# A change to a kernel

A Trainium2 kernel in Tile for eight cores. Each change is traced through the code before it is run; then its result is given, and at the end why.

## The inputs

From the reference program:

~~~python
kernel_name = 'mk_xattn_ffn_d1_seqx_r4_fa5268'
~~~

The reference program's inputs, by name, type and shape, before any split over the cores:

~~~text
x: bfloat16 [16, 512, 256]
ctx_768: bfloat16 [16, 1601, 192]
L0_xattn_Wq: bfloat16 [256, 256]
L0_xattn_Wk: bfloat16 [192, 256]
L0_xattn_Wv: bfloat16 [192, 256]
L0_xattn_Wo: bfloat16 [256, 256]
L0_xattn_bo: bfloat16 [256]
L0_ffn_w_gate: bfloat16 [704, 256]
L0_ffn_w_up: bfloat16 [704, 256]
L0_ffn_w_down: bfloat16 [256, 704]
~~~

## The kernel

This version passes the check below.

~~~python
from concourse import mybir
import concourse.bass as bass
from concourse.masks import make_identity
A = mybir.AluOpType
AF = mybir.ActivationFunctionType
AX = mybir.AxisListType
F32 = mybir.dt.float32
BF = mybir.dt.bfloat16
I32 = mybir.dt.int32
PSUM = bass.MemoryType.PSUM
B = 2
N = 512
M = 1601
NCH = 13
MT = 65
D = 256
C = 192
FF = 704
def input_shard_spec():
    core = ("core_a", "core_b", "hbm")
    return {"x": (core, None, None), "ctx_768": (core, None, None)}
class Kern:
    def __init__(self, tc, ins, outs):
        self.tc, self.nc, self.ins, self.out = tc, tc.nc, ins, outs[0]
    def quant(self, src, P, F, dst, pre, pool_tt):
        nc, w = self.nc, self.work
        nb = F // 16
        blk = lambda ap: ap.rearrange("p (b k) -> p b k", k=16)
        bc = lambda ap: ap.unsqueeze(2).to_broadcast([P, nb, 16])
        tt = nc.gpsimd.tensor_tensor if pool_tt else nc.vector.tensor_tensor
        am = w.tile([P, nb], F32, name="q_am", tag="q_am")
        sc = w.tile([P, nb], F32, name="q_sc", tag="q_sc")
        r = w.tile([P, nb], F32, name="q_r", tag="q_r")
        v = w.tile([P, F], F32, name="q_v", tag="q_v")
        e = w.tile([P, F], I32, name="q_e", tag="q_e", bufs=1)
        m = w.tile([P, F], BF, name="q_m", tag="q_m")
        t = w.tile([P, F], BF, name="q_t", tag="q_t")
        q = w.tile([P, F], BF, name="q_q", tag="q_q")
        nc.vector.tensor_reduce(out=am[:], in_=blk(src), axis=AX.X, op=A.max, apply_absolute_value=True)
        nc.vector.tensor_scalar(out=sc[:], in0=am[:], scalar1=pre / 6.0, scalar2=1e-12, op0=A.mult, op1=A.max)
        nc.vector.reciprocal(out=r[:], in_=sc[:])
        nc.vector.tensor_scalar(out=r[:], in0=r[:], scalar1=pre * (1.0 - 2.0 ** -20), scalar2=None, op0=A.mult)
        tt(out=blk(v[:]), in0=blk(src), in1=bc(r[:]), op=A.mult)
        nc.vector.tensor_scalar(out=e[:], in0=v[:].bitcast(I32), scalar1=0x7F800000, scalar2=None, op0=A.bitwise_and)
        nc.vector.tensor_scalar(out=m[:], in0=e[:].bitcast(F32), scalar1=1.0, scalar2=96.0, op0=A.max, op1=A.mult)
        tt(out=t[:], in0=v[:], in1=m[:], op=A.add)
        tt(out=q[:], in0=t[:], in1=m[:], op=A.subtract)
        tt(out=blk(dst), in0=blk(q[:]), in1=bc(sc[:]), op=A.mult)
    def consts(self):
        nc, k = self.nc, self.keep
        self.ident_b = k.tile([128, 128], BF, name="ident_b")
        self.ident_f = k.tile([128, 128], F32, name="ident_f")
        make_identity(nc, self.ident_b[:])
        make_identity(nc, self.ident_f[:])
        self.mhalf = k.tile([128, 4], F32, name="mhalf")
        nc.gpsimd.memset(self.mhalf[:], -0.5)
    def load(self):
        nc, k, ins = self.nc, self.keep, self.ins
        self.xs, self.cs = [], []
        for b in range(B):
            self.xs.append(k.tile([128, 4, D], BF, name=f"xs{b}"))
            self.cs.append(k.tile([128, NCH, C], BF, name=f"cs{b}"))
        self.wq_r = k.tile([128, 2, D], BF, name="wq_r")
        self.wk_r = k.tile([128, 2, D], BF, name="wk_r")
        self.wv = k.tile([128, 2, D], BF, name="wv")
        self.wo = k.tile([128, 2, D], BF, name="wo")
        self.bo = k.tile([128, D], BF, name="bo")
        def ld_x(b, eng):
            eng.dma_start(out=self.xs[b][:], in_=ins["x"][b].rearrange("(t p) d -> p t d", p=128))
        def ld_c(b, eng, eng2):
            src = ins["ctx_768"][b][0:1536].rearrange("(p c) k -> p c k", c=12)
            for i, e in ((0, eng), (1, eng2)):
                e.dma_start(out=self.cs[b][:, 6 * i:6 * i + 6, :], in_=src[:, 6 * i:6 * i + 6, :])
            eng2.dma_start(out=self.cs[b][0:MT, 12, :], in_=ins["ctx_768"][b][1536:M])
        ld_x(0, nc.sync)
        ld_c(0, nc.scalar, nc.sync)
        nc.scalar.dma_start(out=self.wk_r[:, 0, :], in_=ins["L0_xattn_Wk"][0:128])
        nc.scalar.dma_start(out=self.wk_r[0:64, 1, :], in_=ins["L0_xattn_Wk"][128:C])
        nc.sync.dma_start(out=self.wq_r[:], in_=ins["L0_xattn_Wq"][:, :].rearrange("(k p) e -> p k e", p=128))
        nc.scalar.dma_start(out=self.wv[:, 0, :], in_=ins["L0_xattn_Wv"][0:128])
        nc.scalar.dma_start(out=self.wv[0:64, 1, :], in_=ins["L0_xattn_Wv"][128:C])
        ld_x(1, nc.sync)
        ld_c(1, nc.sync, nc.sync)
        nc.sync.dma_start(out=self.wo[:], in_=ins["L0_xattn_Wo"][:, :].rearrange("(k p) e -> p k e", p=128))
        nc.sync.dma_start(out=self.bo[:], in_=ins["L0_xattn_bo"][:].unsqueeze(0).to_broadcast([128, D]))
        self.wg_r = k.tile([128, 6, D], BF, name="wg_r")
        self.wu_r = k.tile([128, 6, D], BF, name="wu_r")
        self.wd_r = k.tile([128, 2, FF], BF, name="wd_r")
        for t, nm in ((self.wg_r, "L0_ffn_w_gate"), (self.wu_r, "L0_ffn_w_up")):
            nc.sync.dma_start(out=t[:, 0:5, :], in_=ins[nm][0:640].rearrange("(i p) k -> p i k", p=128))
            nc.sync.dma_start(out=t[0:64, 5, :], in_=ins[nm][640:FF])
        nc.sync.dma_start(out=self.wd_r[:], in_=ins["L0_ffn_w_down"][:, :].rearrange("(i p) k -> p i k", p=128))
    def pads(self):
        nc, k = self.nc, self.keep
        self.wq = k.tile([128, 2, 16, 32], BF, name="wq")
        self.wk = k.tile([128, 2, 16, 32], BF, name="wk")
        nc.vector.memset(self.wk[:], 0.0)
        nc.vector.memset(self.wq[:], 0.0)
        nc.vector.tensor_copy(out=self.wk[:, 0, :, 0:16], in_=self.wk_r[:, 0, :].rearrange("p (h d) -> p h d", d=16))
        nc.vector.tensor_copy(out=self.wk[0:64, 1, :, 0:16], in_=self.wk_r[0:64, 1, :].rearrange("p (h d) -> p h d", d=16))
        for i in range(2):
            nc.vector.tensor_scalar(out=self.wq[:, i, :, 0:16], in0=self.wq_r[:, i, :].rearrange("p (h d) -> p h d", d=16),
                                    scalar1=0.25, scalar2=None, op0=A.mult)
        self.va = [k.tile([128, NCH, 16, 32], BF, name=f"va{b}") for b in range(B)]
        for b in range(B):
            nc.gpsimd.memset(self.va[b][:], 0.0)
            nc.gpsimd.memset(self.va[b][:, :, :, 16:17], 1.0)
    def ln(self, src, P, T, dst, tag):
        nc, w = self.nc, self.work
        st = w.tile([128, T, 6], F32, name="ln_st" + tag, tag="ln_st" + tag)
        mv = w.tile([128, T, 2], F32, name="ln_mv" + tag, tag="ln_mv" + tag)
        rs = w.tile([128, T], F32, name="ln_rs" + tag, tag="ln_rs" + tag)
        for t in range(T):
            nc.vector.bn_stats(out=st[:, t, :], in_=src(t))
        for t in range(T):
            nc.vector.bn_aggr(out=mv[:, t, :], in_=st[:, t, :])
        nc.vector.tensor_scalar(out=rs[:], in0=mv[:, :, 1], scalar1=1e-5, scalar2=None, op0=A.add)
        nc.gpsimd.tensor_tensor(out=rs[:], in0=rs[:], in1=self.mhalf[:, 0:T], op=A.pow)
        for t in range(T):
            nc.vector.tensor_scalar(out=dst(t), in0=src(t), scalar1=mv[:, t, 0:1], scalar2=rs[:, t:t + 1],
                                    op0=A.subtract, op1=A.mult)
    def evict(self, out, in_, i):
        if i % 2 and self.startup:
            self.nc.scalar.copy(out=out, in_=in_)
        else:
            self.nc.vector.tensor_copy(out=out, in_=in_)
    def ps_m(self, shape, dt):
        return self.psm.tile(shape, dt, name="pm", tag="m")
    def ps_big(self, shape, dt):
        return self.pss.tile(shape, dt, name="psb", tag="s")
    def prep(self, b):
        nc, k, w = self.nc, self.keep, self.work
        self.startup = b == 0
        xn = w.tile([128, 4, D], BF, name="xn", tag="xn", bufs=1)
        xT = w.tile([128, 2, N], BF, name="xT", tag="xT", bufs=1)
        self.ln(lambda t: self.xs[b][:, t, :], 128, 4, lambda t: xn[:, t, :], "1")
        cT0 = w.tile([128, M], BF, name="cT0", tag="cT0", bufs=1)
        cT1 = w.tile([64, M], BF, name="cT1", tag="cT1", bufs=1)
        n = 0
        for part, (dst, w0, pw) in enumerate(((cT0, 0, 128), (cT1, 128, 64))):
            for c0 in range(0, NCH, 8):
                cc = list(range(c0, min(NCH, c0 + 8)))
                ps = self.ps_m([128, 1024], BF)
                tot = 0
                for c in cc:
                    mm = 128 if c < 12 else MT
                    nc.tensor.transpose(ps[0:pw, (c - c0) * 128:(c - c0) * 128 + mm], self.cs[b][0:mm, c, w0:w0 + pw],
                                        self.ident_b[0:mm, 0:mm])
                    tot += mm
                self.evict(dst[0:pw, c0 * 128:c0 * 128 + tot], ps[0:pw, 0:tot], n)
                n += 1
        for kk in range(2):
            ps = self.ps_m([128, 1024], BF)
            for t in range(4):
                nc.tensor.transpose(ps[:, t * 128:(t + 1) * 128], xn[:, t, kk * 128:(kk + 1) * 128], self.ident_b[:])
            self.evict(xT[:, kk, :], ps[:, 0:N], n)
            n += 1
        self.kT[b], self.qT[b] = [], []
        for g in range(4):
            kt = k.tile([128, NCH * 128], BF, name=f"kT{b}{g}")
            nc.gpsimd.memset(kt[:, M:NCH * 128], 0.0)
            qt = k.tile([128, N], BF, name=f"qT{b}{g}")
            self.kT[b].append(kt)
            self.qT[b].append(qt)
            ps = self.ps_m([128, N], F32)
            for kk in range(2):
                nc.tensor.matmul(ps[:], lhsT=self.wq[:, kk, 4 * g:4 * g + 4, :], rhs=xT[:, kk, :], start=kk == 0, stop=kk == 1)
            self.evict(qt[:], ps[:], n)
            n += 1
            for m0 in range(0, M, 512):
                mm = min(512, M - m0)
                ps = self.ps_m([128, 512], F32)
                nc.tensor.matmul(ps[:, 0:mm], lhsT=self.wk[:, 0, 4 * g:4 * g + 4, :], rhs=cT0[:, m0:m0 + mm], start=True, stop=False)
                nc.tensor.matmul(ps[:, 0:mm], lhsT=self.wk[0:64, 1, 4 * g:4 * g + 4, :], rhs=cT1[:, m0:m0 + mm], start=False, stop=True)
                self.evict(kt[:, m0:m0 + mm], ps[:, 0:mm], n)
                n += 1
            if g == 0:
                for c in range(NCH):
                    mm = 128 if c < 12 else MT
                    ps = self.ps_m([128, 512], F32)
                    nc.tensor.matmul(ps[0:mm, 0:D], lhsT=cT0[:, c * 128:c * 128 + mm], rhs=self.wv[:, 0, :], start=True, stop=False)
                    nc.tensor.matmul(ps[0:mm, 0:D], lhsT=cT1[:, c * 128:c * 128 + mm], rhs=self.wv[0:64, 1, :], start=False, stop=True)
                    self.evict(self.va[b][0:mm, c, :, 0:16], ps[0:mm, 0:D].rearrange("p (h d) -> p h d", d=16), n)
                    n += 1
    def attn(self, b, after_group):
        nc, w = self.nc, self.work
        blocks = [(g, c, j) for g in range(4) for c in range(NCH) for j in range(4)]
        o = {}
        for u0 in range(0, len(blocks), 3):
            bl = blocks[u0:u0 + 3]
            s = self.pss.tile([128, 1536], F32, name="s", tag="s")
            p = self.pp.tile([128, 1536], BF, name="p", tag="p")
            for i, (g, c, j) in enumerate(bl):
                r = slice(32 * j, 32 * j + 32)
                nc.tensor.matmul(s[:, i * 512:(i + 1) * 512], lhsT=self.kT[b][g][r, c * 128:c * 128 + 128],
                                 rhs=self.qT[b][g][r, :], start=True, stop=True)
            pr = 128 if any(c < 12 for _, c, _ in bl) else MT
            nc.scalar.activation(out=p[0:pr, 0:512 * len(bl)], in_=s[0:pr, 0:512 * len(bl)], func=AF.Exp)
            done = []
            for i, (g, c, j) in enumerate(bl):
                mm = 128 if c < 12 else MT
                if g not in o:
                    o[g] = self.pso.tile([128, 512], F32, name="o", tag="o")
                nc.tensor.matmul(o[g][32 * j:32 * j + 32, :], lhsT=self.va[b][0:mm, c, 4 * g + j, :],
                                 rhs=p[0:mm, i * 512:(i + 1) * 512], start=c == 0, stop=c == NCH - 1)
                if c == NCH - 1 and j == 3:
                    done.append(g)
            for g in done:
                self.norm(b, g, o[g])
                after_group(g)
    def norm(self, b, g, o):
        nc, w = self.nc, self.work
        os = w.tile([128, 512], F32, name="os", tag="os", bufs=1)
        nc.vector.tensor_copy(out=os[:], in_=o[:])
        ps = self.ps_m([128, 512], F32)
        for t in range(4):
            nc.tensor.transpose(ps[:, t * 128:(t + 1) * 128], os[:, t * 128:(t + 1) * 128], self.ident_f[:])
        v = ps[:].rearrange("p (t h e) -> p t h e", t=4, h=4)
        rc = w.tile([128, 4, 4], F32, name="rc", tag="rc")
        nc.vector.reciprocal(out=rc[:], in_=v[:, :, :, 16])
        for t in range(4):
            nc.vector.tensor_tensor(out=self.on[b][:, t, 64 * g:64 * g + 64].rearrange("p (h d) -> p h d", d=16), in0=v[:, t, :, 0:16],
                                    in1=rc[:, t, :].unsqueeze(2).to_broadcast([128, 4, 16]), op=A.mult)
    def weights(self):
        nc, k, w = self.nc, self.keep, self.work
        self.wgT = k.tile([128, 2, FF], BF, name="wgT")
        self.wuT = k.tile([128, 2, FF], BF, name="wuT")
        self.wdT = k.tile([128, 6, D], BF, name="wdT")
        for src, dst in ((self.wg_r, self.wgT), (self.wu_r, self.wuT)):
            wq = src
            for i0, ni, P in ((0, 2, 128), (2, 2, 128), (4, 1, 128), (5, 1, 64)):
                self.quant(src[0:P, i0:i0 + ni, :].rearrange("p i k -> p (i k)"), P, ni * D,
                           wq[0:P, i0:i0 + ni, :].rearrange("p i k -> p (i k)"), 1.0, True)
            for kk in range(2):
                ps = self.ps_m([128, 1024], BF)
                for i in range(6):
                    P = 128 if i < 5 else 64
                    nc.tensor.transpose(ps[:, i * 128:i * 128 + P], wq[0:P, i, kk * 128:(kk + 1) * 128], self.ident_b[0:P, 0:P])
                nc.vector.tensor_copy(out=dst[:, kk, :], in_=ps[:, 0:FF])
        wq = self.wd_r
        for i in range(2):
            self.quant(self.wd_r[:, i, :], 128, FF, wq[:, i, :], 1.0, True)
        for c0, nch in ((0, 4), (4, 2)):
            ps = self.ps_m([128, 1024], BF)
            for c in range(c0, c0 + nch):
                P = 128 if c < 5 else 64
                for i in range(2):
                    nc.tensor.transpose(ps[0:P, (c - c0) * 256 + i * 128:(c - c0) * 256 + i * 128 + 128], wq[:, i, c * 128:c * 128 + P],
                                        self.ident_b[:])
            for c in range(c0, c0 + nch):
                P = 128 if c < 5 else 64
                nc.vector.tensor_copy(out=self.wdT[0:P, c, :], in_=ps[0:P, (c - c0) * 256:(c - c0) * 256 + 256])
    def ffn(self, b, t):
        nc, w = self.nc, self.work
        psb = self.ps_m([128, 1024], BF)
        for kk in range(2):
            nc.tensor.transpose(psb[:, kk * 128:(kk + 1) * 128], self.on[b][:, t, kk * 128:(kk + 1) * 128], self.ident_b[:])
        oT = w.tile([128, 2, 128], BF, name="oT", tag="oT")
        nc.vector.tensor_copy(out=oT[:].rearrange("p k n -> p (k n)"), in_=psb[:, 0:256])
        xb = w.tile([128, D], F32, name="xb", tag="xb")
        nc.gpsimd.tensor_tensor(out=xb[:], in0=self.xs[b][:, t, :], in1=self.bo[:], op=A.add)
        ps = self.ps_m([128, 512], F32)
        for kk in range(2):
            nc.tensor.matmul(ps[:, 0:D], lhsT=oT[:, kk, :], rhs=self.wo[:, kk, :], start=kk == 0, stop=kk == 1)
        x1 = w.tile([128, D], F32, name="x1", tag="x1")
        nc.vector.tensor_tensor(out=x1[:], in0=ps[:, 0:D], in1=xb[:], op=A.add)
        h0 = w.tile([128, D], F32, name="h0", tag="h0")
        self.ln(lambda _: x1[:], 128, 1, lambda _: h0[:], "2")
        hq = w.tile([128, D], BF, name="hq", tag="hq")
        self.quant(h0[:], 128, D, hq[:], 1.0, False)
        psb = self.ps_m([128, 1024], BF)
        for kk in range(2):
            nc.tensor.transpose(psb[:, kk * 128:(kk + 1) * 128], hq[:, kk * 128:(kk + 1) * 128], self.ident_b[:])
        hT = w.tile([128, 2, 128], BF, name="hT", tag="hT")
        nc.vector.tensor_copy(out=hT[:].rearrange("p k n -> p (k n)"), in_=psb[:, 0:256])
        h2 = w.tile([128, FF], F32, name="h2", tag="h2")
        for f0 in range(0, FF, 256):
            fw = min(256, FF - f0)
            ps = self.ps_m([128, 512], F32)
            for o0, wT in ((0, self.wgT), (256, self.wuT)):
                for kk in range(2):
                    nc.tensor.matmul(ps[:, o0:o0 + fw], lhsT=hT[:, kk, :], rhs=wT[:, kk, f0:f0 + fw], start=kk == 0, stop=kk == 1)
            th = w.tile([128, 256], F32, name="th", tag="th")
            nc.scalar.activation(out=th[:, 0:fw], in_=ps[:, 0:fw], func=AF.Tanh, scale=0.5)
            w1 = w.tile([128, 256], F32, name="w1", tag="w1")
            nc.vector.scalar_tensor_tensor(out=w1[:, 0:fw], in0=th[:, 0:fw], scalar=1.0, in1=ps[:, 0:fw], op0=A.add, op1=A.mult)
            nc.vector.tensor_tensor(out=h2[:, f0:f0 + fw], in0=w1[:, 0:fw], in1=ps[:, 256:256 + fw], op=A.mult)
        gq = w.tile([128, FF], BF, name="gq", tag="gq")
        self.quant(h2[:], 128, FF, gq[:], 0.5, False)
        psb = self.ps_m([128, 1024], BF)
        gT = w.tile([128, 6, 128], BF, name="gT", tag="gT", bufs=1)
        for i in range(6):
            P = 128 if i < 5 else 64
            nc.tensor.transpose(psb[0:P, i * 128:(i + 1) * 128], gq[:, i * 128:i * 128 + P], self.ident_b[:])
        nc.vector.tensor_copy(out=gT[:, 0:5, :].rearrange("p i n -> p (i n)"), in_=psb[:, 0:640])
        nc.vector.tensor_copy(out=gT[0:64, 5, :], in_=psb[0:64, 640:768])
        ps = self.ps_m([128, 512], F32)
        for i in range(6):
            P = 128 if i < 5 else 64
            nc.tensor.matmul(ps[:, 0:D], lhsT=gT[0:P, i, :], rhs=self.wdT[0:P, i, :], start=i == 0, stop=i == 5)
        nc.vector.tensor_tensor(out=self.mine[b][:, t, :], in0=ps[:, 0:D], in1=x1[:], op=A.add)
    def gather(self, b):
        nc, tc = self.nc, self.tc
        mine, every = self.mine[b], self.every[b]
        with tc.collective(replica_groups=[list(range(8))], shared_outs=[every[:]], sems=1) as cc:
            (recv,) = cc.sems
            cc.remote_dma_broadcast_einops(every[:], mine[:].rearrange("p t d -> p (t d)"), remote_sem=recv, repeat="R p f -> S p R f")
            cc.wait_inc(recv, 16, acquire=[every[:]])
        ov = self.out[:, :, :].rearrange("(r b) (t p) d -> b p r t d", b=B, p=128)[b]
        ev = every[:].rearrange("p r (t d) -> p r t d", t=4)
        for r in range(8):
            (nc.sync if r % 2 else nc.scalar).dma_start(out=ov[:, r], in_=ev[:, r])
    def run(self):
        tc = self.tc
        with (
            tc.tile_pool(name="keep", bufs=1) as self.keep,
            tc.tile_pool(name="work", bufs=2) as self.work,
            tc.tile_pool(name="pp", bufs=3) as self.pp,
            tc.tile_pool(name="pss", bufs=2, space=PSUM) as self.pss,
            tc.tile_pool(name="pso", bufs=1, space=PSUM) as self.pso,
            tc.tile_pool(name="psm", bufs=1, space=PSUM) as self.psm,
        ):
            k = self.keep
            self.kT, self.qT = {}, {}
            self.mine = [k.tile([128, 4, D], BF, name=f"mine{b}") for b in range(B)]
            self.on = [k.tile([128, 4, D], BF, name=f"on{b}") for b in range(B)]
            self.every = [k.tile([128, 8, 4 * D], BF, name=f"every{b}") for b in range(B)]
            self.load()
            self.consts()
            self.pads()
            self.prep(0)
            self.startup = False
            def ag0(g):
                if g == 0:
                    self.prep(1)
                if g == 1:
                    self.weights()
            def ag1(g):
                self.ffn(0, g)
            self.attn(0, ag0)
            self.attn(1, ag1)
            self.gather(0)
            for t in range(4):
                self.ffn(1, t)
            self.gather(1)
def kernel(tc, ins, outs):
    Kern(tc, ins, outs).run()
~~~

## The check

Each version is built for the chip and then run in the instruction-level simulator with its race detector on. The run must end, and the outputs must be finite and agree with the reference within bounds. A version can fail by a data race, a semaphore race, a deadlock, NaN or inf, wrong values, a read of memory that it has not written, or a refusal by the build. The simulator fills memory that was never written with NaN and refuses most reads of bytes that still belong to an earlier tile. Tile gives a tile its slot at its first write; tiles of one tag take their slots in the order in which the code first writes them, while other ready work may be reordered; a deadlock over slots is found when the kernel is built. The race detector takes semaphore waits and drains, with what follows from them, as order. Queue order serves between TensorE's matmuls and transposes, except in the row-tile case below; on another engine it does not order a compute instruction's write after an earlier compute instruction's read, whatever the distance. It also counts as data races, when nothing orders them, two engines on one PSUM bank and 32-partition quadrant, reads included; two matmuls from different row tiles of one tiling mode into one bank and quadrant; and two Pool instructions in which different Q7 cores both read or both write the same 16 partitions, the cores being counted from each operand's start partition. A wait on an engine's compute instruction covers its earlier compute instructions. Most reads of SBUF or PSUM bytes last written under another tensor's name are refused, padding included.

## Change 1, to the kernel above

~~~diff
--- before.py
+++ after.py
@@ -101,9 +101,8 @@
         for i in range(2):
             nc.vector.tensor_scalar(out=self.wq[:, i, :, 0:16], in0=self.wq_r[:, i, :].rearrange("p (h d) -> p h d", d=16),
                                     scalar1=0.25, scalar2=None, op0=A.mult)
-        self.va = [k.tile([128, NCH, 16, 32], BF, name=f"va{b}") for b in range(B)]
+        self.va = [k.tile([128, NCH, 16, 17], BF, name=f"va{b}") for b in range(B)]
         for b in range(B):
-            nc.gpsimd.memset(self.va[b][:], 0.0)
             nc.gpsimd.memset(self.va[b][:, :, :, 16:17], 1.0)
     def ln(self, src, P, T, dst, tag):
         nc, w = self.nc, self.work
@@ -119,137 +118,168 @@
         for t in range(T):
             nc.vector.tensor_scalar(out=dst(t), in0=src(t), scalar1=mv[:, t, 0:1], scalar2=rs[:, t:t + 1],
                                     op0=A.subtract, op1=A.mult)
-    def evict(self, out, in_, i):
-        if i % 2 and self.startup:
+    def evict(self, out, in_):
+        self.ev += 1
+        if self.ev % 2 and self.startup:
             self.nc.scalar.copy(out=out, in_=in_)
         else:
             self.nc.vector.tensor_copy(out=out, in_=in_)
     def ps_m(self, shape, dt):
-        return self.psm.tile(shape, dt, name="pm", tag="m")
-    def ps_big(self, shape, dt):
-        return self.pss.tile(shape, dt, name="psb", tag="s")
-    def prep(self, b):
-        nc, k, w = self.nc, self.keep, self.work
-        self.startup = b == 0
-        xn = w.tile([128, 4, D], BF, name="xn", tag="xn", bufs=1)
-        xT = w.tile([128, 2, N], BF, name="xT", tag="xT", bufs=1)
-        self.ln(lambda t: self.xs[b][:, t, :], 128, 4, lambda t: xn[:, t, :], "1")
-        cT0 = w.tile([128, M], BF, name="cT0", tag="cT0", bufs=1)
-        cT1 = w.tile([64, M], BF, name="cT1", tag="cT1", bufs=1)
-        n = 0
+        return self.psm_cur.tile(shape, dt, name="pm", tag="m")
+    def ctx_T(self, b):
+        nc, k = self.nc, self.keep
+        cT0, cT1 = self.cT[b] = (self.work.tile([128, M], BF, name="cT0", tag="cT0", bufs=1),
+                                 self.work.tile([64, M], BF, name="cT1", tag="cT1", bufs=1))
         for part, (dst, w0, pw) in enumerate(((cT0, 0, 128), (cT1, 128, 64))):
             for c0 in range(0, NCH, 8):
-                cc = list(range(c0, min(NCH, c0 + 8)))
                 ps = self.ps_m([128, 1024], BF)
                 tot = 0
-                for c in cc:
+                for c in range(c0, min(NCH, c0 + 8)):
                     mm = 128 if c < 12 else MT
                     nc.tensor.transpose(ps[0:pw, (c - c0) * 128:(c - c0) * 128 + mm], self.cs[b][0:mm, c, w0:w0 + pw],
                                         self.ident_b[0:mm, 0:mm])
                     tot += mm
-                self.evict(dst[0:pw, c0 * 128:c0 * 128 + tot], ps[0:pw, 0:tot], n)
-                n += 1
+                self.evict(dst[0:pw, c0 * 128:c0 * 128 + tot], ps[0:pw, 0:tot])
+                yield
+    def x_T(self, b):
+        nc, w = self.nc, self.work
+        xn = w.tile([128, 4, D], BF, name="xn", tag="xn", bufs=1)
+        self.xT[b] = w.tile([128, 2, N], BF, name="xT", tag="xT", bufs=1)
+        self.ln(lambda t: self.xs[b][:, t, :], 128, 4, lambda t: xn[:, t, :], "1")
+        yield
+        ps = self.ps_m([128, 1024], BF)
         for kk in range(2):
-            ps = self.ps_m([128, 1024], BF)
             for t in range(4):
-                nc.tensor.transpose(ps[:, t * 128:(t + 1) * 128], xn[:, t, kk * 128:(kk + 1) * 128], self.ident_b[:])
-            self.evict(xT[:, kk, :], ps[:, 0:N], n)
-            n += 1
-        self.kT[b], self.qT[b] = [], []
-        for g in range(4):
-            kt = k.tile([128, NCH * 128], BF, name=f"kT{b}{g}")
-            nc.gpsimd.memset(kt[:, M:NCH * 128], 0.0)
-            qt = k.tile([128, N], BF, name=f"qT{b}{g}")
-            self.kT[b].append(kt)
-            self.qT[b].append(qt)
-            ps = self.ps_m([128, N], F32)
-            for kk in range(2):
-                nc.tensor.matmul(ps[:], lhsT=self.wq[:, kk, 4 * g:4 * g + 4, :], rhs=xT[:, kk, :], start=kk == 0, stop=kk == 1)
-            self.evict(qt[:], ps[:], n)
-            n += 1
-            for m0 in range(0, M, 512):
-                mm = min(512, M - m0)
-                ps = self.ps_m([128, 512], F32)
-                nc.tensor.matmul(ps[:, 0:mm], lhsT=self.wk[:, 0, 4 * g:4 * g + 4, :], rhs=cT0[:, m0:m0 + mm], start=True, stop=False)
-                nc.tensor.matmul(ps[:, 0:mm], lhsT=self.wk[0:64, 1, 4 * g:4 * g + 4, :], rhs=cT1[:, m0:m0 + mm], start=False, stop=True)
-                self.evict(kt[:, m0:m0 + mm], ps[:, 0:mm], n)
-                n += 1
-            if g == 0:
-                for c in range(NCH):
-                    mm = 128 if c < 12 else MT
-                    ps = self.ps_m([128, 512], F32)
-                    nc.tensor.matmul(ps[0:mm, 0:D], lhsT=cT0[:, c * 128:c * 128 + mm], rhs=self.wv[:, 0, :], start=True, stop=False)
-                    nc.tensor.matmul(ps[0:mm, 0:D], lhsT=cT1[:, c * 128:c * 128 + mm], rhs=self.wv[0:64, 1, :], start=False, stop=True)
-                    self.evict(self.va[b][0:mm, c, :, 0:16], ps[0:mm, 0:D].rearrange("p (h d) -> p h d", d=16), n)
-                    n += 1
-    def attn(self, b, after_group):
-        nc, w = self.nc, self.work
-        blocks = [(g, c, j) for g in range(4) for c in range(NCH) for j in range(4)]
-        o = {}
-        for u0 in range(0, len(blocks), 3):
-            bl = blocks[u0:u0 + 3]
-            s = self.pss.tile([128, 1536], F32, name="s", tag="s")
-            p = self.pp.tile([128, 1536], BF, name="p", tag="p")
-            for i, (g, c, j) in enumerate(bl):
-                r = slice(32 * j, 32 * j + 32)
-                nc.tensor.matmul(s[:, i * 512:(i + 1) * 512], lhsT=self.kT[b][g][r, c * 128:c * 128 + 128],
-                                 rhs=self.qT[b][g][r, :], start=True, stop=True)
-            pr = 128 if any(c < 12 for _, c, _ in bl) else MT
-            nc.scalar.activation(out=p[0:pr, 0:512 * len(bl)], in_=s[0:pr, 0:512 * len(bl)], func=AF.Exp)
-            done = []
-            for i, (g, c, j) in enumerate(bl):
+                nc.tensor.transpose(ps[:, kk * 512 + t * 128:kk * 512 + (t + 1) * 128], xn[:, t, kk * 128:(kk + 1) * 128], self.ident_b[:])
+        self.evict(self.xT[b][:].rearrange("p k n -> p (k n)"), ps[:])
+        yield
+    def qk(self, b, g):
+        nc, k = self.nc, self.keep
+        cT0, cT1 = self.cT[b]
+        xT = self.xT[b]
+        kt = self.kT[b][g] = k.tile([128, NCH * 128], BF, name=f"kT{b}{g}")
+        qt = self.qT[b][g] = k.tile([128, N], BF, name=f"qT{b}{g}")
+        nc.gpsimd.memset(kt[:, M:NCH * 128], 0.0)
+        for m0 in range(0, M, 512):
+            mm = min(512, M - m0)
+            ps = self.ps_m([128, 512], F32)
+            nc.tensor.matmul(ps[:, 0:mm], lhsT=self.wk[:, 0, 4 * g:4 * g + 4, :], rhs=cT0[:, m0:m0 + mm], start=True, stop=False)
+            nc.tensor.matmul(ps[:, 0:mm], lhsT=self.wk[0:64, 1, 4 * g:4 * g + 4, :], rhs=cT1[:, m0:m0 + mm], start=False, stop=True)
+            self.evict(kt[:, m0:m0 + mm], ps[:, 0:mm])
+            yield
+        ps = self.ps_m([128, N], F32)
+        for kk in range(2):
+            nc.tensor.matmul(ps[:], lhsT=self.wq[:, kk, 4 * g:4 * g + 4, :], rhs=xT[:, kk, :], start=kk == 0, stop=kk == 1)
+        self.evict(qt[:], ps[:])
+        yield
+    def vproj(self, b):
+        nc = self.nc
+        cT0, cT1 = self.cT[b]
+        for c0 in range(0, NCH, 2):
+            nc2 = min(2, NCH - c0)
+            ps = self.ps_m([128, 512], F32)
+            for c in range(c0, c0 + nc2):
                 mm = 128 if c < 12 else MT
-                if g not in o:
-                    o[g] = self.pso.tile([128, 512], F32, name="o", tag="o")
-                nc.tensor.matmul(o[g][32 * j:32 * j + 32, :], lhsT=self.va[b][0:mm, c, 4 * g + j, :],
-                                 rhs=p[0:mm, i * 512:(i + 1) * 512], start=c == 0, stop=c == NCH - 1)
-                if c == NCH - 1 and j == 3:
-                    done.append(g)
-            for g in done:
-                self.norm(b, g, o[g])
-                after_group(g)
-    def norm(self, b, g, o):
-        nc, w = self.nc, self.work
-        os = w.tile([128, 512], F32, name="os", tag="os", bufs=1)
-        nc.vector.tensor_copy(out=os[:], in_=o[:])
+                o = (c - c0) * D
+                nc.tensor.matmul(ps[0:mm, o:o + D], lhsT=cT0[:, c * 128:c * 128 + mm], rhs=self.wv[:, 0, :], start=True, stop=False)
+                nc.tensor.matmul(ps[0:mm, o:o + D], lhsT=cT1[:, c * 128:c * 128 + mm], rhs=self.wv[0:64, 1, :], start=False, stop=True)
+            mm = 128 if c0 < 12 else MT
+            self.evict(self.va[b][0:mm, c0:c0 + nc2, :, 0:16].rearrange("p c h d -> p (c h) d"),
+                       ps[0:mm, 0:D * nc2].rearrange("p (h d) -> p h d", d=16))
+            yield
+    def phase(self, b, n0, W):
+        per = 512 // W
+        for sg in range(4 // per):
+            pairs = [(sg * per + gl, c) for c in range(NCH) for gl in range(per)]
+            for i in range(NCH):
+                for j in range(4):
+                    yield dict(b=b, n0=n0, W=W, j=j, pairs=pairs[i * per:(i + 1) * per], first=i == 0, last=i == NCH - 1, sg=sg)
+    def scores(self, un):
+        nc = self.nc
+        s = self.pss.tile([128, 1536], F32, name="s", tag="s")
+        for i, bk in enumerate(un):
+            r = slice(32 * bk["j"], 32 * bk["j"] + 32)
+            W = bk["W"]
+            for q, (g, c) in enumerate(bk["pairs"]):
+                nc.tensor.matmul(s[:, i * 512 + q * W:i * 512 + (q + 1) * W], lhsT=self.kT[bk["b"]][g][r, c * 128:c * 128 + 128],
+                                 rhs=self.qT[bk["b"]][g][r, bk["n0"]:bk["n0"] + W], start=True, stop=True)
+        return s
+    def exp(self, un, s):
+        p = self.pp.tile([128, 1536], BF, name="p", tag="p")
+        self.nc.scalar.activation(out=p[:, 0:512 * len(un)], in_=s[:, 0:512 * len(un)], func=AF.Exp)
+        return p
+    def av(self, un, p):
+        nc = self.nc
+        done = None
+        for i, bk in enumerate(un):
+            W, j, b = bk["W"], bk["j"], bk["b"]
+            per = 512 // W
+            for q, (g, c) in enumerate(bk["pairs"]):
+                mm = 128 if c < 12 else MT
+                gl = g % per
+                nc.tensor.matmul(self.o[32 * j:32 * j + 17, gl * W:(gl + 1) * W], lhsT=self.va[b][0:mm, c, 4 * g + j, :],
+                                 rhs=p[0:mm, i * 512 + q * W:i * 512 + (q + 1) * W], start=bk["first"] and q == 0, stop=c == NCH - 1,
+                                 skip_group_check=True)
+            if bk["last"] and j == 3:
+                done = bk
+                self.norm_a(bk)
+        return done
+    def norm_a(self, bk):
+        bk["os"] = os = self.work.tile([128, 512], F32, name="os", tag="os")
+        self.nc.vector.tensor_copy(out=os[:], in_=self.o[:])
+    def norm_b(self, bk):
+        nc, w, os = self.nc, self.work, bk["os"]
+        b, W, sg = bk["b"], bk["W"], bk["sg"]
         ps = self.ps_m([128, 512], F32)
         for t in range(4):
             nc.tensor.transpose(ps[:, t * 128:(t + 1) * 128], os[:, t * 128:(t + 1) * 128], self.ident_f[:])
         v = ps[:].rearrange("p (t h e) -> p t h e", t=4, h=4)
         rc = w.tile([128, 4, 4], F32, name="rc", tag="rc")
         nc.vector.reciprocal(out=rc[:], in_=v[:, :, :, 16])
-        for t in range(4):
-            nc.vector.tensor_tensor(out=self.on[b][:, t, 64 * g:64 * g + 64].rearrange("p (h d) -> p h d", d=16), in0=v[:, t, :, 0:16],
-                                    in1=rc[:, t, :].unsqueeze(2).to_broadcast([128, 4, 16]), op=A.mult)
-    def weights(self):
-        nc, k, w = self.nc, self.keep, self.work
+        nt = W // 128
+        per = 512 // W
+        for gl in range(per):
+            g = sg * per + gl
+            t0 = bk["n0"] // 128
+            for tl in range(nt):
+                i = gl * nt + tl
+                nc.vector.tensor_tensor(out=self.on[b][:, t0 + tl, 64 * g:64 * g + 64].rearrange("p (h d) -> p h d", d=16),
+                                        in0=v[:, i, :, 0:16], in1=rc[:, i, :].unsqueeze(2).to_broadcast([128, 4, 16]), op=A.mult)
+        yield
+    def w_quant(self):
+        for src in (self.wg_r, self.wu_r):
+            for i0, ni, P in ((0, 2, 128), (2, 2, 128), (4, 1, 128), (5, 1, 64)):
+                ap = src[0:P, i0:i0 + ni, :].rearrange("p i k -> p (i k)")
+                self.quant(ap, P, ni * D, ap, 1.0, True)
+                yield
+        for i in range(2):
+            self.quant(self.wd_r[:, i, :], 128, FF, self.wd_r[:, i, :], 1.0, True)
+            yield
+    def w_T(self):
+        nc, k = self.nc, self.keep
         self.wgT = k.tile([128, 2, FF], BF, name="wgT")
         self.wuT = k.tile([128, 2, FF], BF, name="wuT")
         self.wdT = k.tile([128, 6, D], BF, name="wdT")
         for src, dst in ((self.wg_r, self.wgT), (self.wu_r, self.wuT)):
-            wq = src
-            for i0, ni, P in ((0, 2, 128), (2, 2, 128), (4, 1, 128), (5, 1, 64)):
-                self.quant(src[0:P, i0:i0 + ni, :].rearrange("p i k -> p (i k)"), P, ni * D,
-                           wq[0:P, i0:i0 + ni, :].rearrange("p i k -> p (i k)"), 1.0, True)
             for kk in range(2):
                 ps = self.ps_m([128, 1024], BF)
                 for i in range(6):
                     P = 128 if i < 5 else 64
-                    nc.tensor.transpose(ps[:, i * 128:i * 128 + P], wq[0:P, i, kk * 128:(kk + 1) * 128], self.ident_b[0:P, 0:P])
+                    nc.tensor.transpose(ps[:, i * 128:i * 128 + P], src[0:P, i, kk * 128:(kk + 1) * 128], self.ident_b[0:P, 0:P])
                 nc.vector.tensor_copy(out=dst[:, kk, :], in_=ps[:, 0:FF])
-        wq = self.wd_r
-        for i in range(2):
-            self.quant(self.wd_r[:, i, :], 128, FF, wq[:, i, :], 1.0, True)
+                yield
         for c0, nch in ((0, 4), (4, 2)):
             ps = self.ps_m([128, 1024], BF)
             for c in range(c0, c0 + nch):
                 P = 128 if c < 5 else 64
                 for i in range(2):
-                    nc.tensor.transpose(ps[0:P, (c - c0) * 256 + i * 128:(c - c0) * 256 + i * 128 + 128], wq[:, i, c * 128:c * 128 + P],
-                                        self.ident_b[:])
-            for c in range(c0, c0 + nch):
-                P = 128 if c < 5 else 64
-                nc.vector.tensor_copy(out=self.wdT[0:P, c, :], in_=ps[0:P, (c - c0) * 256:(c - c0) * 256 + 256])
+                    nc.tensor.transpose(ps[0:P, (c - c0) * 256 + i * 128:(c - c0) * 256 + i * 128 + 128],
+                                        self.wd_r[:, i, c * 128:c * 128 + P], self.ident_b[:])
+            nf = 4 if c0 == 0 else 1
+            nc.vector.tensor_copy(out=self.wdT[:, c0:c0 + nf, :].rearrange("p c d -> p (c d)"), in_=ps[:, 0:256 * nf])
+            if c0:
+                nc.vector.tensor_copy(out=self.wdT[0:64, 5, :], in_=ps[0:64, 256:512])
+            yield
     def ffn(self, b, t):
         nc, w = self.nc, self.work
         psb = self.ps_m([128, 1024], BF)
@@ -259,6 +289,7 @@
         nc.vector.tensor_copy(out=oT[:].rearrange("p k n -> p (k n)"), in_=psb[:, 0:256])
         xb = w.tile([128, D], F32, name="xb", tag="xb")
         nc.gpsimd.tensor_tensor(out=xb[:], in0=self.xs[b][:, t, :], in1=self.bo[:], op=A.add)
+        yield
         ps = self.ps_m([128, 512], F32)
         for kk in range(2):
             nc.tensor.matmul(ps[:, 0:D], lhsT=oT[:, kk, :], rhs=self.wo[:, kk, :], start=kk == 0, stop=kk == 1)
@@ -268,11 +299,13 @@
         self.ln(lambda _: x1[:], 128, 1, lambda _: h0[:], "2")
         hq = w.tile([128, D], BF, name="hq", tag="hq")
         self.quant(h0[:], 128, D, hq[:], 1.0, False)
+        yield
         psb = self.ps_m([128, 1024], BF)
         for kk in range(2):
             nc.tensor.transpose(psb[:, kk * 128:(kk + 1) * 128], hq[:, kk * 128:(kk + 1) * 128], self.ident_b[:])
         hT = w.tile([128, 2, 128], BF, name="hT", tag="hT")
         nc.vector.tensor_copy(out=hT[:].rearrange("p k n -> p (k n)"), in_=psb[:, 0:256])
+        yield
         h2 = w.tile([128, FF], F32, name="h2", tag="h2")
         for f0 in range(0, FF, 256):
             fw = min(256, FF - f0)
@@ -280,6 +313,7 @@
             for o0, wT in ((0, self.wgT), (256, self.wuT)):
                 for kk in range(2):
                     nc.tensor.matmul(ps[:, o0:o0 + fw], lhsT=hT[:, kk, :], rhs=wT[:, kk, f0:f0 + fw], start=kk == 0, stop=kk == 1)
+            yield "hold"
             th = w.tile([128, 256], F32, name="th", tag="th")
             nc.scalar.activation(out=th[:, 0:fw], in_=ps[:, 0:fw], func=AF.Tanh, scale=0.5)
             w1 = w.tile([128, 256], F32, name="w1", tag="w1")
@@ -287,6 +321,7 @@
             nc.vector.tensor_tensor(out=h2[:, f0:f0 + fw], in0=w1[:, 0:fw], in1=ps[:, 256:256 + fw], op=A.mult)
         gq = w.tile([128, FF], BF, name="gq", tag="gq")
         self.quant(h2[:], 128, FF, gq[:], 0.5, False)
+        yield
         psb = self.ps_m([128, 1024], BF)
         gT = w.tile([128, 6, 128], BF, name="gT", tag="gT", bufs=1)
         for i in range(6):
@@ -294,54 +329,122 @@
             nc.tensor.transpose(psb[0:P, i * 128:(i + 1) * 128], gq[:, i * 128:i * 128 + P], self.ident_b[:])
         nc.vector.tensor_copy(out=gT[:, 0:5, :].rearrange("p i n -> p (i n)"), in_=psb[:, 0:640])
         nc.vector.tensor_copy(out=gT[0:64, 5, :], in_=psb[0:64, 640:768])
+        yield
         ps = self.ps_m([128, 512], F32)
         for i in range(6):
             P = 128 if i < 5 else 64
             nc.tensor.matmul(ps[:, 0:D], lhsT=gT[0:P, i, :], rhs=self.wdT[0:P, i, :], start=i == 0, stop=i == 5)
         nc.vector.tensor_tensor(out=self.mine[b][:, t, :], in0=ps[:, 0:D], in1=x1[:], op=A.add)
-    def gather(self, b):
+        yield
+    def gather(self, b, t0, nt):
         nc, tc = self.nc, self.tc
-        mine, every = self.mine[b], self.every[b]
+        mine, every = self.mine[b][:, t0:t0 + nt, :], self.every.tile([128, 8, nt * D], BF, name=f"every{b}{t0}")
         with tc.collective(replica_groups=[list(range(8))], shared_outs=[every[:]], sems=1) as cc:
             (recv,) = cc.sems
-            cc.remote_dma_broadcast_einops(every[:], mine[:].rearrange("p t d -> p (t d)"), remote_sem=recv, repeat="R p f -> S p R f")
+            cc.remote_dma_broadcast_einops(every[:], mine.rearrange("p t d -> p (t d)"), remote_sem=recv, repeat="R p f -> S p R f")
             cc.wait_inc(recv, 16, acquire=[every[:]])
         ov = self.out[:, :, :].rearrange("(r b) (t p) d -> b p r t d", b=B, p=128)[b]
-        ev = every[:].rearrange("p r (t d) -> p r t d", t=4)
+        ev = every[:].rearrange("p r (t d) -> p r t d", t=nt)
         for r in range(8):
-            (nc.sync if r % 2 else nc.scalar).dma_start(out=ov[:, r], in_=ev[:, r])
+            nc.sync.dma_start(out=ov[:, r, t0:t0 + nt], in_=ev[:, r])
+    def drain(self, gen):
+        for _ in gen:
+            pass
+    def main(self):
+        nc = self.nc
+        stream = []
+        for b, n0, W in ((0, 0, 512), (1, 0, 256), (1, 256, 128), (1, 384, 128)):
+            stream += list(self.phase(b, n0, W))
+        units = [stream[i:i + 3] for i in range(0, len(stream), 3)]
+        queue = []
+        state = dict(hold=None, active=[])
+        def chain(*gens):
+            for g in gens:
+                yield from g
+        def step():
+            if state["hold"] is not None:
+                g = state["hold"]
+            else:
+                while len(state["active"]) < 3 and queue:
+                    state["active"].append(queue.pop(0))
+                if not state["active"]:
+                    return
+                g = state["active"].pop(0)
+            try:
+                r = next(g)
+            except StopIteration:
+                state["hold"] = None
+                step()
+                return
+            if r == "hold":
+                state["hold"] = g
+            else:
+                state["hold"] = None
+                state["active"].append(g)
+        queue.append(chain(self.vproj(0), *[self.qk(0, g) for g in range(1, 4)], self.x_T(1), self.ctx_T(1),
+                           *[self.qk(1, g) for g in range(4)], self.vproj(1), self.w_T()))
+        wq = self.w_quant()
+        ss = {0: self.scores(units[0]), 1: self.scores(units[1])}
+        for u, un in enumerate(units):
+            p = self.exp(un, ss.pop(u))
+            if u + 2 < len(units):
+                ss[u + 2] = self.scores(units[u + 2])
+            done = self.av(un, p)
+            if done is not None:
+                if u == len(units) - 1:
+                    return done
+                self.drain(self.norm_b(done))
+                if done["b"] == 0 and done["sg"] == 3:
+                    queue += [self.ffn(0, t) for t in range(4)]
+                    queue.append(self.gath_gen(0, 0, 4))
+                if done["b"] == 1 and done["n0"] == 0 and done["sg"] == 1:
+                    queue += [chain(self.ffn(1, 0)), chain(self.ffn(1, 1)), self.gath_gen(1, 0, 2)]
+                if done["n0"] == 256:
+                    queue += [chain(self.ffn(1, 2))]
+            else:
+                step()
+            if u % 6 == 5:
+                next(wq, None)
+            if u == len(units) - 2:
+                while state["active"] or queue:
+                    step()
+    def gath_gen(self, b, t0, nt):
+        yield
+        yield
+        self.gather(b, t0, nt)
     def run(self):
         tc = self.tc
         with (
             tc.tile_pool(name="keep", bufs=1) as self.keep,
             tc.tile_pool(name="work", bufs=2) as self.work,
             tc.tile_pool(name="pp", bufs=3) as self.pp,
-            tc.tile_pool(name="pss", bufs=2, space=PSUM) as self.pss,
+            tc.tile_pool(name="every", bufs=1) as self.every,
             tc.tile_pool(name="pso", bufs=1, space=PSUM) as self.pso,
             tc.tile_pool(name="psm", bufs=1, space=PSUM) as self.psm,
         ):
             k = self.keep
-            self.kT, self.qT = {}, {}
+            self.ev = 0
+            self.kT, self.qT, self.cT, self.xT = [{}, {}], [{}, {}], {}, {}
             self.mine = [k.tile([128, 4, D], BF, name=f"mine{b}") for b in range(B)]
             self.on = [k.tile([128, 4, D], BF, name=f"on{b}") for b in range(B)]
-            self.every = [k.tile([128, 8, 4 * D], BF, name=f"every{b}") for b in range(B)]
+            self.o = self.pso.tile([128, 512], F32, name="o")
             self.load()
             self.consts()
+            self.nc.vector.memset(self.o[:], 0.0)
             self.pads()
-            self.prep(0)
+            self.startup = True
+            with tc.tile_pool(name="pst", bufs=6, space=PSUM) as self.psm_cur:
+                self.drain(self.ctx_T(0))
+                self.drain(self.x_T(0))
+                self.drain(self.qk(0, 0))
             self.startup = False
-            def ag0(g):
-                if g == 0:
-                    self.prep(1)
-                if g == 1:
-                    self.weights()
-            def ag1(g):
-                self.ffn(0, g)
-            self.attn(0, ag0)
-            self.attn(1, ag1)
-            self.gather(0)
-            for t in range(4):
-                self.ffn(1, t)
-            self.gather(1)
+            self.psm_cur = self.psm
+            with tc.tile_pool(name="pss", bufs=2, space=PSUM, reuse_waits="tile") as self.pss:
+                with tc.manual_schedule(engines={mybir.EngineType.PE, mybir.EngineType.Activation}):
+                    done = self.main()
+            with tc.tile_pool(name="pst2", bufs=6, space=PSUM, reuse_waits="tile") as self.psm_cur:
+                self.drain(self.norm_b(done))
+                self.drain(self.ffn(1, 3))
+                self.gather(1, 2, 2)
 def kernel(tc, ins, outs):
     Kern(tc, ins, outs).run()
~~~

### Trace

1. The diff, in order.
 - `pads`: `va{b}` shrinks from `[128,13,16,32]` to `[128,13,16,17]`. The zero memset goes and only the ones memset of column 16 stays.
 - `evict`: counter `self.ev` replaces the argument. `ps_m` draws from `psm_cur`.
 - `prep` splits into the generators `ctx_T`, `x_T`, `qk` and `vproj`, with tags cT0, cT1, xn, xT and m.
 - `attn` becomes `phase`, `scores`, `exp` and `av`. There is one persistent PSUM tile `self.o`, with 17 output rows per head and shared-bank groups for W of 256 and 128.
 - `norm` splits into `norm_a` and `norm_b`, and `os` takes two slots.
 - `weights` splits into `w_quant` and `w_T`, and `wdT` is evicted in wider copies.
 - `ffn` gains yields and a `"hold"`. `gather` works on ranges of t, with a new pool `every`.
 - `main` is a software-pipelined driver under `manual_schedule` for PE and Activation.
 - `run`: PSUM pools pso, psm, then pst, pss and pst2.

2. PSUM space. pso is 1 bank and psm is 1 bank. pst is 6, pss is 2 x 6 KiB = 6 banks, and pst2 is 6. These three open one after another, so the peak is 8 banks, exactly what a partition has. In SBUF, each va falls from 13312 to 7072 bytes and `os` grows by 2048. `every` totals 16 KiB + 8 KiB + 8 KiB, the same 32 KiB as before. Growth is negative.

3. Are the 17-row outputs safe with full reads of `self.o`? `norm_a` copies `self.o[:]`, all 128 partitions. Rows 32j+17 to 32j+31 are never matmul outputs in this version. `self.nc.vector.memset(self.o[:], 0.0)` wrote them, so the fp32 transposes of `os` see zeros there. That closes it.

4. Accumulation bits. For W=512 each block has one pair, and `start=bk["first"] and q == 0` opens every head's quadrant at c=0. For W=256, pair q=0 clears the bank in quadrant j. Pair q=1 then writes columns 256:512 without start, finds clear bits and overwrites. At c=1 both add. For W=128 the four pairs behave the same way with columns gl*128. The Trainium skill's PSUM page allows `first_mm` only on the first matmul in a bank and quadrant when the groups use disjoint columns, which holds here. The quadrants of different j are independent. At c=12, 65 partitions of p and va are used.

5. Who writes va before `av` reads it? The writers are the memset of column 16 and `self.evict(self.va[b][0:mm, c0:c0 + nc2, :, 0:16]...)` in `vproj`. The startup drains are `ctx_T(0)`, `x_T(0)` and `qk(0, 0)`; `vproj(0)` is not among them. It is only put in `queue` as the first member of `chain(...)`, and a generator does nothing until `next`.

6. First trip of `main`. Before the loop come scores for units 0 and 1. At u=0: `p = self.exp(un, ss.pop(u))`, then `self.scores(units[2])`, then `done = self.av(un, p)`, and only afterwards `step()`. Unit 0 holds blocks (g=0, c=0) with j=0, 1, 2. Its matmuls take `lhsT=self.va[b][0:mm, c, 4 * g + j, :]`, which is `va0[0:128, 0, j, 0:17]`. Columns 0:16 of those heads have no writer at that point, and column 16 holds 1.0.

7. Could Tile place the vproj write first? Dependencies are tracked from the order in which the code issues instructions. The later eviction into `va0[:, 0:2, :, 0:16]` therefore becomes a write after that read and must wait for the matmul. PE is also in manual order, so the vproj matmuls come after unit 0's `av`. No schedule supplies the bytes. Did the removed line cover them? `nc.gpsimd.memset(self.va[b][:], 0.0)` is gone too, so not even zeros are there. The slot is in `keep`, allocated once, so the bytes are never-written memory.

8. Second trip. After u=0, one `step()` runs vproj for c=0,1. Unit 1 is (c=0, j=3), (c=1, j=0), (c=1, j=1), which is covered. Unit 2 reaches c=2, and the second step has covered c=2,3. Unit 16 holds blocks 48 to 50, c=12, and the seventh vproj step came at u=6. So only unit 0 is early, and its three matmuls are certain.

9. Are kT and qT in time? `kT[0][1]` is first used by block 52, in unit 17, whose scores are issued at u=15. Fifteen steps (u=0 to 14) precede that. vproj takes 7 yields and qk(0,1) takes 5, so 12 are needed. That holds. In `qk` the pad memset covers columns 1601:1664 and four pieces cover 0:1601, so `scores` reads written bytes.

10. The hold tile against `norm_b`. When `"hold"` is pending and a group ends, `norm_b` asks for the single m slot while the held `ps` still awaits Tanh and two Vector reads. The next transposes on PE wait for that release. Tanh follows exp(u+1) on Activation, and exp(u+1) needs scores issued on PE at u-1, before those transposes. No cycle forms from these lines. How `manual_schedule` itself treats this is not printed.

11. Remaining places. In `w_T`, the second group copies chunk 4 at 128 partitions and chunk 5 only at 64, so no unwritten PSUM is read. The merge `p c h d -> p (c h) d` has strides 272 = 16 x 17, which is regular. `gather` writes disjoint output ranges (t 0:4, 0:2, 2:4). The internals of the collective are not shown.

12. Weighing. The certain fault is the first trip's `av`, which reads `va0` columns 0:16 of chunk 0 for heads 0 to 2 before anything writes them. It comes before any FFN, hold or gather work, and no ordering avoids it. If the simulator let the read through, the NaN fill would enter `self.o` and appear as NaN, the second-best label. The expected first failure is the read of never-written memory.

Verdict before the run: it reads memory that it has not written, or goes out of bounds (chance of passing: 4 in 100).

### Result

The version deadlocked.

~~~text
concourse.bass_interp.DeadlockException: Deadlock detected!
Tile xb_1573 (needed by I-1574, InstTensorTensor from kernel.py::291) is waiting for a slot of tag 'xb' (without tag= or offset=, a tile's tag is its name) of pool 'work' (bufs=2); all of that tag's slots are held by xb_1529, xb_1551.
Tile oT_1571 (needed by I-1572, InstTensorCopy from kernel.py::289) is waiting for a slot of tag 'oT' (without tag= or offset=, a tile's tag is its name) of pool 'work' (bufs=2); all of that tag's slots are held by oT_1527, oT_1549.
Tile pm_1590 (needed by I-1591, InstMatmult from kernel.py::295) is waiting for a slot of tag 'm' of pool 'psm' (bufs=1); all of that tag's slots are held by pm_1568.
If the tiles on a line above must be live at the same time, raise bufs= for their tag or give some of them another tag.
Core 0, ins I-1592, InstMatmult from kernel.py::295 deadlocked waiting for instruction I-1591, InstMatmult from kernel.py::295 to start in instruction I-1592
Core 0, ins I-1594, InstTensorTensor from kernel.py::297 deadlocked waiting for instruction I-1592, InstMatmult from kernel.py::295 to complete in instruction I-1594
Core 0, ins I-1599, InstBNStats from kernel.py::113 deadlocked waiting for instruction I-1594, InstTensorTensor from kernel.py::297 to complete in instruction I-1599
Core 0, ins I-1600, InstBNStatsAggregate from kernel.py::115 deadlocked waiting for instruction I-1599, InstBNStats from kernel.py::113 to complete in instruction I-1600
Core 0, ins I-1601, InstTensorScalarPtr from kernel.py::116 deadlocked waiting for instruction I-1600, InstBNStatsAggregate from kernel.py::115 to complete in instruction I-1601
Core 0, ins I-1602, InstTensorTensor from kernel.py::117 deadlocked waiting for instruction I-1601, InstTensorScalarPtr from kernel.py::116 to complete in instruction I-1602
[cut]
~~~

## Trying a fix

The message names a ring of waits on core 0. `while len(state["active"]) < 3 and queue` lets three `ffn` generators take turns, while `oT` and `xb` have bufs=2 and `m` has one slot. The third generator's transposes fill pm_1568. Its copy I-1572 (line 289) needs oT_1571, whose slots oT_1527 and oT_1549 hold; likewise xb_1573. The first generator's matmuls I-1591 and I-1592 (line 295) would free an `oT`, but pm_1590 needs the slot that the copy must free. Two generators would repeat this at `gT`, bufs=1, which lives across a yield. A late `ffn` also lets `gath_gen`, after two yields, read unwritten `mine`. A repair has to keep one generator open at a time, which cures all three. Step 7's unwritten `va0` also needs one vproj step before unit 0's `av`.

~~~diff
--- before.py
+++ after.py
@@ -366,5 +366,5 @@
                 g = state["hold"]
             else:
-                while len(state["active"]) < 3 and queue:
+                while len(state["active"]) < 1 and queue:
                     state["active"].append(queue.pop(0))
                 if not state["active"]:
@@ -386,4 +386,5 @@
         wq = self.w_quant()
         ss = {0: self.scores(units[0]), 1: self.scores(units[1])}
+        step()
         for u, un in enumerate(units):
             p = self.exp(un, ss.pop(u))
~~~

One open generator releases `oT`, `xb`, `gT` and `m` in code order, and each gather follows its `ffn` calls. The early step writes `va0` chunks 0 and 1. The first chain's 61 steps end at u=62, before unit 69. Its `w_T` steps on `wd_r` come at u=61 and 62, after the last quantisation at u=59. The held `ps` against `norm_b` forms no ring. What remains is the collective inside `manual_schedule` and pool reuse, so passing is likelier than not. Chance of passing: 77 in 100.

The patched version passed the check.

The run confirms that the build orders this version and that the check passes; it was not run on a chip. It tested neither hunk alone, so the early `step()` rests on the code. The patch cures the ring but adds more order than needed: the `ffn` calls and the gathers no longer take turns. "A repair has to keep one generator open at a time" is false: by the code, two would do with `bufs=2` on `gT`.

## Why change 1 failed

A slot returns only after its tile's readers, and Tile gives the slots of a tag in the order in which the code writes its tiles. The matmuls that read oT_1527 need the one `m` slot, which pm_1568, written earlier in the code, holds until the copy I-1572 has read it, and that copy waits for an `oT` slot. The order of the tags alone closes this ring, so it does not turn on the manual order of PE. Before the change `ffn` was a plain function that ran to its end before the next call, so its slots came free in code order.

On a chip. The build stops while the instructions are being ordered, so no program exists and nothing reaches a chip.

The trace in hindsight. Step 10 holds for the pair that it tested, the `"hold"` tile against `norm_b`, but the trace made no other test for a ring of slots. It never rotated three FFNs through the tags, although `< 3`, `bufs=2` and `bufs=1` are all printed.

Step 12 ranked the `va0` read first because it precedes "any FFN, hold or gather work". That is execution order. A slot deadlock is found at the build, before any read executes.

The reading in steps 5 to 8 holds by the code, but no run shows it alone. The patched version lacks that fault, since its added `step()` issues the first `vproj` piece before unit 0's `av`.

Step 11 passed over `gath_gen`. With three active, the gather is issued on its third turn, before `ffn(0, 3)` writes `mine[b][:, t, :]` (not run). In the patched version it starts only after that FFN has ended.

To carry over. When a change interleaves generators over shared tags, rotate the maximum active number by hand: count each tag's tiles live across a yield against its `bufs`, and check whether the instruction that frees one needs a slot that the waiter itself must free.
